# A change to a kernel

A Trainium2 kernel in raw Bass. Each change is traced through the code before it is run; then its result is given, and at the end why.

## The inputs

From the reference program:

~~~python
kernel_name = 'mk_adj_resnorm_d2_adj_128_a2e952'
~~~

The reference program's inputs, by name, type and shape:

~~~text
x: float32 [8192, 128]
adj: float32 [8192, 8192]
L0_gnn_inlayer2: float32 [8192, 256]
L0_gnn_W1: float32 [128, 256]
L0_gnn_w2: float32 [128]
L0_gnn_b2: float32 []
L0_gnn_w3: float32 [128]
L0_gnn_b3: float32 []
L1_gnn_edge_index: int32 [2, 100]
L1_gnn_L: float32 [2, 2]
L1_gnn_mass: float32 [8192]
L1_gnn_evals0: float32 [64]
L1_gnn_evals1: float32 [128]
L1_gnn_diffusion_time: float32 [2, 128]
~~~

## The kernel

This version passes the check below. Parts that the changes do not touch are left out, as marked.

~~~python
import concourse.bass as bass
from concourse import mybir
from contextlib import ExitStack
P = 128
def build(nc, adj, x, in2T, W1, w23, b23, mass_t, evals0, evals1, dt_rows, out):
    fp32, bf16, fp16 = mybir.dt.float32, mybir.dt.bfloat16, mybir.dt.float16
    fp8, u8, u16 = mybir.dt.float8e4, mybir.dt.uint8, mybir.dt.uint16
    ALU, ACT, AX = mybir.AluOpType, mybir.ActivationFunctionType, mybir.AxisListType
    N, C = x.shape
    EMB2 = in2T.shape[0]
    KE = EMB2 // P
    T = N // P
    BT = 8
    BW = BT * P
    NB = T // BT
    NC = NB // 2
    LEAD = 3
    LB = 4
    HB = NB // 2
    Z = 2 * (C + 1)
    ZL = C + 1
    LO = 2.0 ** 11
    ZS = 2.0 ** 6
    YS = 2.0 ** 8
    GS = 2.0 ** -2
    EPS = 1e-5
    SLOPE = 0.01
    EDGE = 0x3F80
    EDGE8 = 1.875
    G = NB
    PI = 8
    NPC = T // PI
    RING = 4
    adjT8 = nc.dram_tensor("adjT8", (T, P, T * P), u8, kind="Internal").ap()
    adj8 = nc.dram_tensor("adj8", (T, P, T * P), u8, kind="Internal").ap()
    adj8_g = adj8.rearrange("t p (g j) -> g t p j", g=G)
    x1_d = nc.dram_tensor("x1_d", (T, P, C), fp32, kind="Internal").ap()
    f2_d = nc.dram_tensor("f2_d", (T, P), fp32, kind="Internal").ap()
    x_t = x.rearrange("(t p) c -> t p c", p=P)
    out_t = out.rearrange("(t p) c -> t p c", p=P)
    adj_t = adj.rearrange("(t p) j -> t p j", p=P)
    ctx = ExitStack()
    with ctx:
        def sb(name, shape, dt):
            return ctx.enter_context(nc.sbuf_tensor(name, shape, dt))
        def sem(name):
            return ctx.enter_context(nc.semaphore(name))
        f2_region = sb("f2_region", [P, N * 4], u8)
        f2row = f2_region[:, :].bitcast(fp32)
        piece_b = f2_region[:, :].rearrange("p (r t j) -> p r t j", r=RING, t=PI)
        piece = f2_region[:, :].bitcast(fp8).rearrange("p (r t j) -> p r t j", r=RING, t=PI)
        z_region = sb("z_region", [P, T * 2 * Z * 2], u8)
        z = z_region[:, :].bitcast(fp16).rearrange("p (t m c) -> p t m c", m=2, c=Z)
# ... lines 54 to 59 left out
        x_all = y_region[:, :].bitcast(fp32).rearrange("p (t c) -> p t c", t=T)
# ... lines 61 to 66 left out
        zt = zt_region[:, :].bitcast(fp32).rearrange("p (m t c) -> p m t c", m=2, t=BT)
# ... lines 68 to 73 left out
        aT_half = sb("aT_half", [P, 2, HB * BW], u8)
        ident = sb("ident", [P, P], bf16)
        prep = m_neg[:, :, :].rearrange("p a b -> p (a b)").bitcast(fp32)
        identf, inv_n, ones, f2T, w1s = (prep[:, 0:P], prep[:, P:2 * P], prep[0:1, 2 * P:3 * P],
                                         prep[0:T, 3 * P:4 * P], prep[:, 4 * P:4 * P + EMB2])
        w23s = sb("w23s", [P, 2], fp32)
        b23s = sb("b23s", [P, 2], fp32)
        v23 = sb("v23", [P, KE, 2], fp32)
        f1 = sb("f1", [P, T], fp32)
        nf1 = sb("nf1", [P, T], fp32)
        f2 = sb("f2", [P, T], fp32)
        top = sb("top", [P, 1], fp32)
        top1 = sb("top1", [1, 1], fp32)
        F2 = sb("F2", [P, 1], fp32)
        tmp_a = sb("tmp_a", [P, T], fp32)
        tmp_b = sb("tmp_b", [P, T], fp32)
        row_pos = sb("row_pos", [P, 2, T], fp32)
        row_neg = sb("row_neg", [P, 2, T], fp32)
        f2s = sb("f2s", [P, T], fp32)
        wj = sb("wj", [P, 2, T], fp32)
# ... lines 94 to 109 left out
        bank = [ctx.enter_context(nc.psum_tensor(f"bank{k}", [P, 512], fp32)) for k in range(8)]
        tp = [bank[4 + k][:, :].bitcast(bf16) for k in range(4)]
        tp_u16 = [bank[4 + k][:, :].bitcast(u16) for k in range(4)]
        tp_hi8 = [bank[4 + k][:, :].bitcast(fp8).rearrange("p (j h) -> p j h", h=2)[:, :, 1] for k in range(4)]
        def acc(ib_par, m):
            return bank[2 * ib_par + m][:, 0:Z]
        weights_loaded, consts_loaded, x_loaded = map(sem, ("weights_loaded", "consts_loaded", "x_loaded"))
        in2_loaded = [sem(f"in2_loaded{k}") for k in range(NB)]
        ident_step, ones_ready = sem("ident_step"), sem("ones_ready")
        v_summed, v_ready, fcol_summed, top_turned, top_spread, f2T_turned, f2T_ready, f2_stored, frow_loaded = map(
            sem, ("v_summed", "v_ready", "fcol_summed", "top_turned", "top_spread", "f2T_turned", "f2T_ready",
                  "f2_stored", "frow_loaded"))
        mean_summed, mean_ready, dve_prep, act_prep = map(sem, ("mean_summed", "mean_ready", "dve_prep", "act_prep"))
        zt_ready = [sem(f"zt_ready{m}") for m in range(2)]
        zhi_ready, zd_ready, zlo_ready = map(sem, ("zhi_ready", "zd_ready", "zlo_ready"))
        adj_loaded = [sem(f"adj_loaded{k}") for k in range(NC)]
        pack_ready = sem("pack_ready")
        pack_stored = [sem(f"pack_stored{k}") for k in range(2)]
# ... lines 128 to 141 left out
        FIN = 13
        FIN3 = 6
        SPEC = 4
        YST = 3
        block = ctx.enter_context(nc.Block())
        def ab(t, shape):
            return t.to_broadcast(shape)
        waits_passed = {n: sem(f"waits_passed_{n}") for n in ("sp", "pool", "dve", "pe")}
        def passed(eng, name):
            eng.sem_inc(waits_passed[name], 1)
        @block.sync
        def _(sp):
            sp.dma_start(w1s[:, :], W1).then_inc(weights_loaded, 16)
            sp.dma_start(w23s[:, :], w23).then_inc(weights_loaded, 16)
            sp.dma_start(b23s[:, :], b23.partition_broadcast(P)).then_inc(weights_loaded, 16)
            for s in range(NB):
                sp.dma_start(in2[:, :, s * BW:(s + 1) * BW],
                             in2T[:, s * BW:(s + 1) * BW].rearrange("(k p) n -> p k n", p=P)
                             ).then_inc(in2_loaded[s], 16)
            sp.dma_start(x_all, x.rearrange("(t p) c -> p t c", p=P)).then_inc(x_loaded, 16)
            def load_adj(ib, c):
                sp.dma_start(stage[:, 2 * c:2 * c + 2, :],
                             adj_t[ib, :, 2 * c * BW:(2 * c + 2) * BW].rearrange("p (b j) -> p b j", b=2)
                             ).then_inc(adj_loaded[c], 16)
            for c in range(NC):
                load_adj(0, c)
            sp.wait_ge(f2T_ready, 1)
            sp.dma_start(f2_d, f2T[:, :]).then_inc(f2_stored, 16)
            sp.wait_ge(f2_stored, 16)
            sp.dma_start(f2row, f2_d.rearrange("t p -> (t p)").partition_broadcast(P)).then_inc(frow_loaded, 16)
            def row_block(ib, last):
                for c in range(NC):
                    sp.wait_ge(label_ready, NB * ib + 2 * c + 2)
                    passed(sp, "sp")
                    sp.wait_ge(pack_ready, NC * ib + c + 1)
                    passed(sp, "sp")
                    if not last:
                        load_adj(ib + 1, c)
                    if c % 2 == 1:
                        sp.dma_start(adj8[ib, :, c // 2 * HB * BW:(c // 2 + 1) * HB * BW], packed[:, c // 2, :]
                                     ).then_inc(pack_stored[c // 2], 16)
# ... lines 183 to 208 left out
            def out_store(ib, par):
                sp.wait_ge(fin3, FIN3 * ib + FIN3)
                passed(sp, "sp")
                sp.dma_start(out_t[ib], x1[:, par, :]).then_inc(out_stored[par], 16)
            def load_slab(ib, k, first):
                if not first:
                    sp.wait_ge(rows_done, ib - RING + 1)
                passed(sp, "sp")
                sp.dma_start(slab_b[:, k, :], adjT8[ib]).then_inc(slab_loaded[k], 16)
            def load_x1(ib, par, first):
                if not first:
                    sp.wait_ge(fin3, FIN3 * (ib - 2) + 2)
                passed(sp, "sp")
                sp.dma_start(xt[:, par, :], x1_d[ib]).then_inc(xr_loaded[par], 16)
# ... lines 223 to 241 left out
        def _(pool):
            pool.memset(ident[:, :], 0.0).then_inc(ident_step, 1)
            pool.memset(identf[:, :], 0.0).then_inc(ident_step, 1)
            pool.memset(inv_n[:, :], 1.0 / N).then_inc(ones_ready, 1)
            pool.memset(ones[:, :], 1.0).then_inc(ones_ready, 1)
            pool.memset(eps[:, :], EPS).then_inc(ones_ready, 1)
            pool.wait_ge(ident_step, 2)
            for m in (ident, identf):
                pool.affine_select(out=m[:, :], in_=m[:, :], compare_op=ALU.not_equal, fill=1.0,
                                   base=0, pattern=[[-1, P]], channel_multiplier=1).then_inc(ident_step, 1)
            pool.dma_start(mass[:, :], mass_t).then_inc(consts_loaded, 16)
            pool.dma_start(ev0[:, :], evals0.partition_broadcast(P)).then_inc(consts_loaded, 16)
            pool.dma_start(ev1[:, :], evals1).then_inc(consts_loaded, 16)
            pool.dma_start(dts[:, :, :], dt_rows.partition_broadcast(P)).then_inc(consts_loaded, 16)
            pool.wait_ge(x_loaded, 16)
            pool.wait_ge(dve_prep, 12)
            for h in range(NB):
                if h >= 1:
                    pool.wait_ge(zlo_ready, 2 * h)
                pool.tensor_tensor(zt[:, 1], x_all[:, h * BT:(h + 1) * BT, :],
                                   wj[:, 1, h * BT:(h + 1) * BT].unsqueeze(2).to_broadcast([P, BT, C]),
                                   ALU.mult).then_inc(zt_ready[1], 1)
            def load_xt(ib, par, first):
                if not first:
                    pool.wait_ge(fin, FIN * (ib - 2) + 9)
                pool.dma_start(xt[:, par, :], x_t[ib]).then_inc(xt_loaded[par], 16)
            def store_x1(ib, par):
                pool.wait_ge(fin, FIN * ib + FIN)
                passed(pool, "pool")
                pool.dma_start(x1_d[ib], x1[:, par, :]).then_inc(x1_stored[par], 16)
            def y_of(ib, par, first=False):
                if not first:
                    pool.wait_ge(y_step, YST * ib)
                pool.wait_ge(fin, FIN * ib + FIN)
                pool.tensor_tensor(ym[:, :], x1[:, par, :], ab(mass[:, bass.ds(ib, 1)], [P, C]), ALU.mult
                                   ).then_inc(y_step, 1)
                pool.wait_ge(y_step, YST * ib + 1)
                pool.tensor_copy(y[:, ib, 0:C], ym[:, :]
                                 ).then_inc(y_step, 1)
                pool.wait_ge(y_step, YST * ib + 2)
                pool.tensor_tensor(y[:, ib, C:2 * C], ym[:, :], y[:, ib, 0:C], ALU.subtract
                                   ).then_inc(y_step, 1)
            pool.wait_ge(zlo_ready, 2 * NB)
            pool.wait_ge(mean_ready, 1)
            def pack(ib, c, first):
                pool.wait_ge(adj_loaded[c], 16 * ib + 16)
                if c % 2 == 0 and not first:
                    pool.wait_ge(pack_stored[c // 2], 16 * ib)
                passed(pool, "pool")
                pool.affine_select(out=packed[:, c // 2, c % 2 * 2 * BW:(c % 2 + 1) * 2 * BW], in_=adj_b[:, c, :],
                                   compare_op=ALU.not_equal, fill=0, base=1, pattern=[[0, 2 * BW]],
                                   channel_multiplier=0).then_inc(pack_ready, 1)
            def row_block(ib, par, first=False):
                pack(ib, 0, False)
                pack(ib, 1, False)
                load_xt(ib, par, first)
                pack(ib, 2, False)
                pack(ib, 3, False)
                store_x1(ib - 1, 1 - par)
                y_of(ib - 1, 1 - par, first)
            for c in range(NC):
                pack(0, c, True)
            load_xt(0, 0, True)
# ... lines 305 to 309 left out
            y_of(T - 1, 1)
        @block.scalar
        def _(act):
            act.wait_ge(f2T_turned, 1)
            act.activation(f2T[:, :], bank[5][0:T, 0:P], ACT.Copy).then_inc(f2T_ready, 1)
            act.wait_ge(dve_prep, 8)
            act.activation(row_pos[:, 0, :], tmp_a[:, :], ACT.Exp, scale=1.0 - SLOPE).then_inc(act_prep, 1)
            act.activation(row_neg[:, 0, :], tmp_b[:, :], ACT.Exp, scale=SLOPE - 1.0).then_inc(act_prep, 1)
            act.activation(wj[:, 0, :], f2s[:, :], ACT.Exp).then_inc(act_prep, 1)
            act.activation(wj[:, 1, :], f2s[:, :], ACT.Exp, scale=SLOPE).then_inc(act_prep, 1)
            act.wait_ge(dve_prep, 10)
            act.activation(e1[:, :], e1[:, :], ACT.Exp, scale=-1.0).then_inc(act_prep, 1)
            def split_high(h, m):
                act.wait_ge(zt_ready[m], h + 1)
                act.activation(z[:, h * BT:(h + 1) * BT, m, 0:C], zt[:, m], ACT.Copy).then_inc(zhi_ready, 1)
            def split_low(h, m):
                act.wait_ge(zd_ready, 2 * h + m + 1)
                act.activation(z[:, h * BT:(h + 1) * BT, m, ZL:ZL + C], zt[:, m], ACT.Copy, scale=LO
                               ).then_inc(zlo_ready, 1)
            def split(h):
                for m in range(2):
                    split_high(h, m)
                for m in range(2):
                    split_low(h, m)
            def bank_out(ib, b, first):
                n = NB * ib + b
                act.wait_ge(transposed, n + 1)
                if not (first and b < 2):
                    act.wait_ge(masks_ready, n - 1)
                if not first and b % HB == 0:
                    act.wait_ge(aT_stored[b // HB], 16 * ib)
                act.activation(labT[:, b % 2, :], tp_u16[b % 4], ACT.Copy).then_inc(labT_ready, 1)
                dst = aT_half[:, b // HB, (b % HB) * BW:(b % HB + 1) * BW].bitcast(fp8)
                act.activation(dst, tp_hi8[b % 4], ACT.Copy, scale=1.0 / EDGE8, saturate=False
                               ).then_inc(aT_ready, 1)
            def store_aT(ib, h):
                act.wait_ge(aT_ready, NB * ib + HB * (h + 1))
                act.dma_start(adjT8[ib, :, h * HB * BW:(h + 1) * HB * BW], aT_half[:, h, :]
                              ).then_inc(aT_stored[h], 16)
            def deviation(ib):
                act.wait_ge(fin, FIN * ib + 11)
                act.activation(sd[:, :], mv[:, 1:2], ACT.Sqrt, bias=eps[:, :]).then_inc(sd_ready, 1)
            def row_block(ib, first):
                for b in range(NB):
                    bank_out(ib, b, first)
                    if b == 0 and not first:
                        store_aT(ib - 1, 1)
                    if b == HB:
                        store_aT(ib, 0)
                    if b == NB - 1 and not first:
                        deviation(ib - 1)
            for h in range(NB):
                split(h)
                if h >= 4:
                    bank_out(0, h - 4, True)
            for b in range(NB - 4, NB):
                bank_out(0, b, True)
                if b == HB:
                    store_aT(0, 0)
            act.wait_ge(ones_ready, 3)
            with act.Fori(1, T) as ib:
                row_block(ib, False)
            store_aT(T - 1, 1)
            deviation(T - 1)
            def group(g, par, first):
                act.wait_ge(piece_used, NPC * g + NPC)
                if not first:
                    act.wait_ge(spec_step, SPEC * g)
                for k in range(4):
                    act.activation(wide_f[0][:, 2 * k:2 * k + 2, :],
                                   bank[4 - 4 * par + k][:, :].rearrange("p (t c) -> p t c", t=2)[:, :, C:2 * C],
                                   ACT.Copy, scale=1.0 / (YS * EDGE8)).then_inc(lo_ready, 1)
                act.wait_ge(e_arg_ready, g + 1)
                act.activation(wide_f[1], wide_f[1], ACT.Exp, scale=-1.0).then_inc(e_ready, 1)
                act.wait_ge(spec_step, SPEC * g + 3)
                act.activation(z2[:, bass.ds(g * BT, BT), 0:C], wide_f[0], ACT.Copy, scale=GS
                               ).then_inc(zh2_ready, 1)
                act.wait_ge(spec_step, SPEC * g + 4)
                act.activation(z2[:, bass.ds(g * BT, BT), C:2 * C], wide_f[2], ACT.Copy, scale=LO
                               ).then_inc(z2_ready, 1)
# ... lines 390 to 394 left out
            def finish(ib, k):
                act.wait_ge(rows_done, ib + 1)
                act.activation(u[:, 0:C], bank[4 + k][:, C:2 * C], ACT.Copy, scale=1.0 / (LO * GS)
                               ).then_inc(lo3_ready, 1)
                act.wait_ge(fin3, FIN3 * ib + 4)
                act.activation(sd[:, :], mv[:, 1:2], ACT.Sqrt, bias=eps[:, :]).then_inc(sd3_ready, 1)
# ... lines 401 to 405 left out
        @block.vector
        def _(dve):
            dve.wait_ge(v_summed, 1)
            dve.tensor_copy(v23[:, :, :], bank[1][:, 0:2 * KE].rearrange("p (k w) -> p k w", k=KE)
                            ).then_inc(v_ready, 1)
            dve.wait_ge(weights_loaded, 48)
            dve.wait_ge(fcol_summed, 1)
            fc = bank[0][:, 0:2 * T].rearrange("p (t w) -> p t w", w=2)
            dve.tensor_scalar(f2[:, :], fc[:, :, 1], b23s[:, 1:2], None, ALU.add).then_inc(dve_prep, 1)
            dve.wait_ge(dve_prep, 1)
            dve.reduce_max(top[:, :], f2[:, :], axis=AX.X).then_inc(dve_prep, 1)
            dve.tensor_scalar(f1[:, :], fc[:, :, 0], b23s[:, 0:1], None, ALU.add).then_inc(dve_prep, 1)
            dve.wait_ge(top_turned, 1)
            dve.reduce_max(top1[:, :], bank[6][0:1, 0:P], axis=AX.X).then_inc(dve_prep, 1)
            dve.wait_ge(top_spread, 1)
            dve.tensor_copy(F2[:, :], bank[7][:, 0:1]).then_inc(dve_prep, 1)
            dve.wait_ge(dve_prep, 5)
            dve.tensor_scalar(tmp_a[:, :], f1[:, :], F2[:, :], 0.0, ALU.add, ALU.min).then_inc(dve_prep, 1)
            dve.tensor_scalar(tmp_b[:, :], f1[:, :], F2[:, :], 0.0, ALU.add, ALU.max).then_inc(dve_prep, 1)
            dve.tensor_scalar(f2s[:, :], f2[:, :], F2[:, :], None, ALU.subtract).then_inc(dve_prep, 1)
            dve.tensor_scalar(nf1[:, :], f1[:, :], -1.0, None, ALU.mult).then_inc(dve_prep, 1)
            dve.wait_ge(consts_loaded, 64)
            dve.tensor_scalar(e1[:, :], dts[:, 1, :], ev1[:, :], None, ALU.mult).then_inc(dve_prep, 1)
            dve.tensor_scalar(mass[:, :], mass[:, :], YS, None, ALU.mult).then_inc(dve_prep, 1)
            dve.wait_ge(act_prep, 4)
            dve.tensor_scalar(wj[:, :, :], wj[:, :, :], ZS, None, ALU.mult).then_inc(dve_prep, 1)
            for r in (row_pos, row_neg):
                dve.tensor_scalar(r[:, 1, :], r[:, 0, :], 1.0 / (ZS * LO), None, ALU.mult).then_inc(dve_prep, 1)
            dve.wait_ge(dve_prep, 14)
            for r in (row_pos, row_neg):
                dve.tensor_scalar(r[:, 0, :], r[:, 0, :], 1.0 / ZS, None, ALU.mult).then_inc(dve_prep, 1)
            for m in range(2):
                dve.tensor_copy(z[:, :, m, C], wj[:, m, :]).then_inc(dve_prep, 1)
            dve.wait_ge(dve_prep, 18)
            for m, d in enumerate((tmp_a, tmp_b)):
                dve.tensor_tensor(d[:, :], wj[:, m, :], z[:, :, m, C], ALU.subtract).then_inc(dve_prep, 1)
            dve.wait_ge(dve_prep, 20)
            for m, d in enumerate((tmp_a, tmp_b)):
                dve.tensor_scalar(z[:, :, m, C + ZL], d[:, :], LO, None, ALU.mult).then_inc(dve_prep, 1)
            dve.wait_ge(x_loaded, 16)
            def table_product(h):
                if h >= 1:
                    dve.wait_ge(zlo_ready, 2 * h - 1)
                dve.tensor_tensor(zt[:, 0], x_all[:, h * BT:(h + 1) * BT, :],
                                  wj[:, 0, h * BT:(h + 1) * BT].unsqueeze(2).to_broadcast([P, BT, C]),
                                  ALU.mult).then_inc(zt_ready[0], 1)
            def table_rest(h, m):
                dve.wait_ge(zhi_ready, 2 * h + m + 1)
                dve.tensor_tensor(zt[:, m], zt[:, m], z[:, h * BT:(h + 1) * BT, m, 0:C], ALU.subtract
                                  ).then_inc(zd_ready, 1)
            def make_label(ib, b, fresh):
                if b % 2 == 0:
                    dve.wait_ge(adj_loaded[b // 2], 16 * ib + 16)
                dve.scalar_tensor_tensor(label[:, b % LB, :], f2row[:, b * BW:(b + 1) * BW], nf1[:, bass.ds(ib, 1)],
                                         adj_hi[:, b, :], ALU.is_gt, ALU.add).then_inc(label_ready, 1)
            def masks(ib, b, fresh):
                n = NB * ib + b
                dve.wait_ge(labT_ready, n + 1)
                if not (fresh and b < 2):
                    dve.wait_ge(multiplied, n - 1)
                dve.tensor_scalar(m_pos[:, b % 2, :], labT[:, b % 2, :], float(EDGE + 1), None, ALU.is_equal)
                dve.tensor_scalar(m_neg[:, b % 2, :], labT[:, b % 2, :], float(EDGE), None, ALU.is_equal
                                  ).then_inc(masks_ready, 1)
# ... lines 469 to 521 left out
            AFTER_MASKS = ((), (0,), (2,), (4,), (6, 7), (9,), (), ())
            AFTER_LABEL = ((), (1,), (3,), (5,), (8,), (10,), (), (11, 12))
            def row_block(ib, par, last, reuse):
                for b in range(NB):
                    masks(ib, b, False)
                    for step in AFTER_MASKS[b]:
                        finish(ib - 1, 1 - par, step, reuse)
                    if b + LEAD < NB:
                        make_label(ib, b + LEAD, False)
                    elif not last:
                        make_label(ib + 1, b + LEAD - NB, False)
                    for step in AFTER_LABEL[b]:
                        finish(ib - 1, 1 - par, step, reuse)
            table_product(0)
            for h in range(NB):
                table_rest(h, 0)
                table_rest(h, 1)
                if h + 1 < NB:
                    table_product(h + 1)
                if h == 3:
                    dve.wait_ge(frow_loaded, 16)
                if h >= 3:
                    make_label(0, h - 3, True)
                if h >= 5:
                    masks(0, h - 5, True)
            dve.wait_ge(mean_summed, 1)
            dve.tensor_copy(xmean[:, :], bank[2][:, 0:C]).then_inc(mean_ready, 1)
            make_label(0, 5, True)
            for b in range(3, NB):
                masks(0, b, True)
                if b + LEAD < NB:
                    make_label(0, b + LEAD, True)
                else:
                    make_label(1, b + LEAD - NB, False)
            row_block(1, 1, False, False)
            row_block(2, 0, False, False)
            row_block(3, 1, False, True)
# ... lines 559 to 628 left out
        def _(pe):
            pe.wait_ge(weights_loaded, 48)
            for k in range(KE):
                last = pe.matmul(bank[1][:, 2 * k:2 * k + 2], w1s[:, k * P:(k + 1) * P], w23s[:, :],
                                 start=True, stop=True)
            last.then_inc(v_summed, 1)
            pe.wait_ge(v_ready, 1)
            for s in range(NB):
                pe.wait_ge(in2_loaded[s], 16)
                for t in range(s * BT, (s + 1) * BT):
                    for k in range(KE):
                        last = pe.matmul(bank[0][:, 2 * t:2 * t + 2], in2[:, k, t * P:(t + 1) * P], v23[:, k, :],
                                         start=(k == 0), stop=(k == KE - 1))
            last.then_inc(fcol_summed, 1)
            pe.wait_ge(ident_step, 4)
            pe.wait_ge(ones_ready, 3)
            pe.wait_ge(dve_prep, 1)
            pe.matmul(bank[5][0:T, 0:P], f2[:, :], identf[:, :], start=True, stop=True).then_inc(f2T_turned, 1)
            pe.wait_ge(dve_prep, 2)
            pe.matmul(bank[6][0:1, 0:P], top[:, :], identf[:, :], start=True, stop=True).then_inc(top_turned, 1)
            pe.wait_ge(dve_prep, 4)
            pe.matmul(bank[7][:, 0:1], ones[:, :], top1[:, :], start=True, stop=True).then_inc(top_spread, 1)
            pe.wait_ge(x_loaded, 16)
            for t in range(T):
                last = pe.matmul(bank[2][:, 0:C], inv_n[:, :], x_all[:, t, :], start=(t == 0), stop=(t == T - 1))
            last.then_inc(mean_summed, 1)
            def transposes(ib, b, fresh):
                n = NB * ib + b
                pe.wait_ge(label_ready, n + 1)
                if not (fresh and b < 4):
                    pe.wait_ge(aT_ready, n - 3)
                for k in range(BT):
                    last = pe.transpose(tp[b % 4][:, k * P:(k + 1) * P], label_t[:, b % LB, k * P:(k + 1) * P],
                                        ident[:, :])
                last.then_inc(transposed, 1)
            def products(ib, b, par, fresh, reuse):
                n = NB * ib + b
                pe.wait_ge(masks_ready, n + 1)
                if fresh:
                    pe.wait_ge(zlo_ready, 2 * b + 2)
                if reuse and b == 0:
                    pe.wait_ge(fin, FIN * ib - 2 * FIN + 4)
                for k in range(BT):
                    t = b * BT + k
                    for m, mask in enumerate((m_pos, m_neg)):
                        last = pe.matmul(acc(par, m), mask[:, b % 2, k * P:(k + 1) * P], z[:, t, m, :],
                                         start=(t == 0), stop=(t == T - 1))
                last.then_inc(multiplied, 1)
            def row_block(ib, par, fresh, last, reuse):
                for b in range(NB):
                    if b + 2 < NB:
                        transposes(ib, b + 2, fresh)
                    elif not last:
                        transposes(ib + 1, b + 2 - NB, False)
                    products(ib, b, par, fresh, reuse)
            pe.wait_ge(f2T_ready, 1)
            pe.wait_ge(dve_prep, 22)
            transposes(0, 0, True)
            transposes(0, 1, True)
            row_block(0, 0, True, False, False)
            row_block(1, 1, False, False, False)
            with pe.Fori(1, T // 2 - 1) as q:
                for par in range(2):
                    row_block(2 * q + par, par, False, False, True)
            row_block(T - 2, 0, False, False, True)
            row_block(T - 1, 1, False, True, True)
            def group(g, par, first):
                if first and par == 0:
                    pe.wait_ge(aT_ready, NB * T)
# ... lines 698 to 740 left out
def kernel(**inputs):
# ... lines 742 to 748 left out
    laid_out = {
        "adj": a["adj"],
        "x": a["x"],
        "in2T": a["L0_gnn_inlayer2"].T,
        "W1": a["L0_gnn_W1"],
        "w23": np.stack([a["L0_gnn_w2"], a["L0_gnn_w3"]], axis=1),
        "b23": np.stack([a["L0_gnn_b2"], a["L0_gnn_b3"]]).reshape(2),
        "mass_t": a["L1_gnn_mass"].reshape(n // P, P).T,
        "evals0": a["L1_gnn_evals0"],
        "evals1": a["L1_gnn_evals1"].reshape(P, 1),
# ... lines 759 to 761 left out
    for name, v in laid_out.items():
        v = np.ascontiguousarray(v)
        arrays[f"in_{name}"] = v
        args.append(nc.dram_tensor(f"in_{name}", v.shape, mb.dt.from_np(v.dtype), kind="ExternalInput").ap())
    out = nc.dram_tensor("out_0", a["x"].shape, mb.dt.float32, kind="ExternalOutput").ap()
# ... lines 767 to 770 left out
~~~

## The check

Each version is built for the chip and then run in the instruction-level simulator with its race detector on. The run must end, and the outputs must be finite and agree with the reference within bounds. A version can fail by a data race, a semaphore race, a deadlock, NaN or inf, wrong values, a read of memory that it has not written, or a refusal by the build. The simulator fills memory that was never written with NaN and refuses most reads of bytes that still belong to an earlier tile.

## Change 1, to the kernel above

~~~diff
--- before.py
+++ after.py
@@ -2,7 +2,7 @@
 from concourse import mybir
 from contextlib import ExitStack
 P = 128
-def build(nc, adj, x, in2T, W1, w23, b23, mass_t, evals0, evals1, dt_rows, out):
+def build(nc, adj, x, in2T, W1, w32, b32, mass_t, evals0, evals1, dt_rows, out):
     fp32, bf16, fp16 = mybir.dt.float32, mybir.dt.bfloat16, mybir.dt.float16
     fp8, u8, u16 = mybir.dt.float8e4, mybir.dt.uint8, mybir.dt.uint16
     ALU, ACT, AX = mybir.AluOpType, mybir.ActivationFunctionType, mybir.AxisListType
@@ -13,6 +13,8 @@
     BT = 8
     BW = BT * P
     NB = T // BT
+    FW = 512
+    FC = N // FW
     NC = NB // 2
     LEAD = 3
     LB = 4
@@ -35,7 +37,7 @@
     adj8 = nc.dram_tensor("adj8", (T, P, T * P), u8, kind="Internal").ap()
     adj8_g = adj8.rearrange("t p (g j) -> g t p j", g=G)
     x1_d = nc.dram_tensor("x1_d", (T, P, C), fp32, kind="Internal").ap()
-    f2_d = nc.dram_tensor("f2_d", (T, P), fp32, kind="Internal").ap()
+    f_d = nc.dram_tensor("f_d", (2, N), fp32, kind="Internal").ap()
     x_t = x.rearrange("(t p) c -> t p c", p=P)
     out_t = out.rearrange("(t p) c -> t p c", p=P)
     adj_t = adj.rearrange("(t p) j -> t p j", p=P)
@@ -47,6 +49,7 @@
             return ctx.enter_context(nc.semaphore(name))
         f2_region = sb("f2_region", [P, N * 4], u8)
         f2row = f2_region[:, :].bitcast(fp32)
+        f_rows = f2row[0:2, :]
         piece_b = f2_region[:, :].rearrange("p (r t j) -> p r t j", r=RING, t=PI)
         piece = f2_region[:, :].bitcast(fp8).rearrange("p (r t j) -> p r t j", r=RING, t=PI)
         z_region = sb("z_region", [P, T * 2 * Z * 2], u8)
@@ -74,15 +77,14 @@
         aT_half = sb("aT_half", [P, 2, HB * BW], u8)
         ident = sb("ident", [P, P], bf16)
         prep = m_neg[:, :, :].rearrange("p a b -> p (a b)").bitcast(fp32)
-        identf, inv_n, ones, f2T, w1s = (prep[:, 0:P], prep[:, P:2 * P], prep[0:1, 2 * P:3 * P],
-                                         prep[0:T, 3 * P:4 * P], prep[:, 4 * P:4 * P + EMB2])
-        w23s = sb("w23s", [P, 2], fp32)
-        b23s = sb("b23s", [P, 2], fp32)
-        v23 = sb("v23", [P, KE, 2], fp32)
-        f1 = sb("f1", [P, T], fp32)
+        identf, ones, w1s = prep[:, 0:P], prep[0:1, P:2 * P], prep[:, 4 * P:4 * P + EMB2]
+        fT = prep[0:T, 2 * P:4 * P].rearrange("t (r p) -> t r p", r=2)
+        inv_n = sb("inv_n", [P, P], fp32)
+        w32s = sb("w32s", [P, 2], fp32)
+        b32s = sb("b32s", [2, 1], fp32)
+        v32 = sb("v32", [P, KE, 2], fp32)
         nf1 = sb("nf1", [P, T], fp32)
-        f2 = sb("f2", [P, T], fp32)
-        top = sb("top", [P, 1], fp32)
+        tops = sb("tops", [1, FC], fp32)
         top1 = sb("top1", [1, 1], fp32)
         F2 = sb("F2", [P, 1], fp32)
         tmp_a = sb("tmp_a", [P, T], fp32)
@@ -111,17 +113,19 @@
         tp = [bank[4 + k][:, :].bitcast(bf16) for k in range(4)]
         tp_u16 = [bank[4 + k][:, :].bitcast(u16) for k in range(4)]
         tp_hi8 = [bank[4 + k][:, :].bitcast(fp8).rearrange("p (j h) -> p j h", h=2)[:, :, 1] for k in range(4)]
+        f_bank = [bank[k][0:2, :] for k in (0, 2, 3)]
         def acc(ib_par, m):
             return bank[2 * ib_par + m][:, 0:Z]
         weights_loaded, consts_loaded, x_loaded = map(sem, ("weights_loaded", "consts_loaded", "x_loaded"))
         in2_loaded = [sem(f"in2_loaded{k}") for k in range(NB)]
         ident_step, ones_ready = sem("ident_step"), sem("ones_ready")
-        v_summed, v_ready, fcol_summed, top_turned, top_spread, f2T_turned, f2T_ready, f2_stored, frow_loaded = map(
-            sem, ("v_summed", "v_ready", "fcol_summed", "top_turned", "top_spread", "f2T_turned", "f2T_ready",
-                  "f2_stored", "frow_loaded"))
+        v_summed, v_ready, f_summed, f_rows_ready, top_step, top_spread, f_stored, fT_loaded, f_turned = map(
+            sem, ("v_summed", "v_ready", "f_summed", "f_rows_ready", "top_step", "top_spread", "f_stored",
+                  "fT_loaded", "f_turned"))
+        f2_spread, spread_by_act, spread_by_dve = map(sem, ("f2_spread", "spread_by_act", "spread_by_dve"))
         mean_summed, mean_ready, dve_prep, act_prep = map(sem, ("mean_summed", "mean_ready", "dve_prep", "act_prep"))
         zt_ready = [sem(f"zt_ready{m}") for m in range(2)]
-        zhi_ready, zd_ready, zlo_ready = map(sem, ("zhi_ready", "zd_ready", "zlo_ready"))
+        zhi_ready, zlo_ready = sem("zhi_ready"), sem("zlo_ready")
         adj_loaded = [sem(f"adj_loaded{k}") for k in range(NC)]
         pack_ready = sem("pack_ready")
         pack_stored = [sem(f"pack_stored{k}") for k in range(2)]
@@ -152,8 +156,8 @@
         @block.sync
         def _(sp):
             sp.dma_start(w1s[:, :], W1).then_inc(weights_loaded, 16)
-            sp.dma_start(w23s[:, :], w23).then_inc(weights_loaded, 16)
-            sp.dma_start(b23s[:, :], b23.partition_broadcast(P)).then_inc(weights_loaded, 16)
+            sp.dma_start(w32s[:, :], w32).then_inc(weights_loaded, 16)
+            sp.dma_start(b32s[:, :], b32).then_inc(weights_loaded, 16)
             for s in range(NB):
                 sp.dma_start(in2[:, :, s * BW:(s + 1) * BW],
                              in2T[:, s * BW:(s + 1) * BW].rearrange("(k p) n -> p k n", p=P)
@@ -165,10 +169,6 @@
                              ).then_inc(adj_loaded[c], 16)
             for c in range(NC):
                 load_adj(0, c)
-            sp.wait_ge(f2T_ready, 1)
-            sp.dma_start(f2_d, f2T[:, :]).then_inc(f2_stored, 16)
-            sp.wait_ge(f2_stored, 16)
-            sp.dma_start(f2row, f2_d.rearrange("t p -> (t p)").partition_broadcast(P)).then_inc(frow_loaded, 16)
             def row_block(ib, last):
                 for c in range(NC):
                     sp.wait_ge(label_ready, NB * ib + 2 * c + 2)
@@ -254,13 +254,14 @@
             pool.dma_start(ev1[:, :], evals1).then_inc(consts_loaded, 16)
             pool.dma_start(dts[:, :, :], dt_rows.partition_broadcast(P)).then_inc(consts_loaded, 16)
             pool.wait_ge(x_loaded, 16)
-            pool.wait_ge(dve_prep, 12)
+            pool.wait_ge(dve_prep, 6)
             for h in range(NB):
-                if h >= 1:
-                    pool.wait_ge(zlo_ready, 2 * h)
-                pool.tensor_tensor(zt[:, 1], x_all[:, h * BT:(h + 1) * BT, :],
-                                   wj[:, 1, h * BT:(h + 1) * BT].unsqueeze(2).to_broadcast([P, BT, C]),
-                                   ALU.mult).then_inc(zt_ready[1], 1)
+                for m in range(2):
+                    if h >= 1:
+                        pool.wait_ge(zlo_ready, 2 * h + m - 1)
+                    pool.tensor_tensor(zt[:, m], x_all[:, h * BT:(h + 1) * BT, :],
+                                       wj[:, m, h * BT:(h + 1) * BT].unsqueeze(2).to_broadcast([P, BT, C]),
+                                       ALU.mult).then_inc(zt_ready[m], 1)
             def load_xt(ib, par, first):
                 if not first:
                     pool.wait_ge(fin, FIN * (ib - 2) + 9)
@@ -282,7 +283,6 @@
                 pool.tensor_tensor(y[:, ib, C:2 * C], ym[:, :], y[:, ib, 0:C], ALU.subtract
                                    ).then_inc(y_step, 1)
             pool.wait_ge(zlo_ready, 2 * NB)
-            pool.wait_ge(mean_ready, 1)
             def pack(ib, c, first):
                 pool.wait_ge(adj_loaded[c], 16 * ib + 16)
                 if c % 2 == 0 and not first:
@@ -298,6 +298,8 @@
                 pack(ib, 2, False)
                 pack(ib, 3, False)
                 store_x1(ib - 1, 1 - par)
+                if first:
+                    pool.wait_ge(mean_ready, 1)
                 y_of(ib - 1, 1 - par, first)
             for c in range(NC):
                 pack(0, c, True)
@@ -310,27 +312,30 @@
             y_of(T - 1, 1)
         @block.scalar
         def _(act):
-            act.wait_ge(f2T_turned, 1)
-            act.activation(f2T[:, :], bank[5][0:T, 0:P], ACT.Copy).then_inc(f2T_ready, 1)
-            act.wait_ge(dve_prep, 8)
+            act.wait_ge(f_rows_ready, FC)
+            act.dma_start(f_d, f_rows).then_inc(f_stored, 16)
+            act.wait_ge(f_stored, 16)
+            act.dma_start(fT, f_d.rearrange("r (t p) -> t r p", p=P)).then_inc(fT_loaded, 16)
+            def spread(s):
+                act.wait_ge(f2_spread, s + 1)
+                act.activation(f2row[:, s * FW:(s + 1) * FW], bank[4 + s % 4][:, :], ACT.Copy
+                               ).then_inc(spread_by_act, 1)
+            for s in range(4):
+                spread(s)
+            act.wait_ge(dve_prep, 2)
+            act.activation(wj[:, 0, :], f2s[:, :], ACT.Exp).then_inc(act_prep, 1)
+            act.activation(wj[:, 1, :], f2s[:, :], ACT.Exp, scale=SLOPE).then_inc(act_prep, 1)
+            act.wait_ge(dve_prep, 4)
             act.activation(row_pos[:, 0, :], tmp_a[:, :], ACT.Exp, scale=1.0 - SLOPE).then_inc(act_prep, 1)
             act.activation(row_neg[:, 0, :], tmp_b[:, :], ACT.Exp, scale=SLOPE - 1.0).then_inc(act_prep, 1)
-            act.activation(wj[:, 0, :], f2s[:, :], ACT.Exp).then_inc(act_prep, 1)
-            act.activation(wj[:, 1, :], f2s[:, :], ACT.Exp, scale=SLOPE).then_inc(act_prep, 1)
-            act.wait_ge(dve_prep, 10)
+            act.wait_ge(dve_prep, 7)
             act.activation(e1[:, :], e1[:, :], ACT.Exp, scale=-1.0).then_inc(act_prep, 1)
+            for s in range(FC - 4, FC):
+                spread(s)
             def split_high(h, m):
                 act.wait_ge(zt_ready[m], h + 1)
-                act.activation(z[:, h * BT:(h + 1) * BT, m, 0:C], zt[:, m], ACT.Copy).then_inc(zhi_ready, 1)
-            def split_low(h, m):
-                act.wait_ge(zd_ready, 2 * h + m + 1)
-                act.activation(z[:, h * BT:(h + 1) * BT, m, ZL:ZL + C], zt[:, m], ACT.Copy, scale=LO
-                               ).then_inc(zlo_ready, 1)
-            def split(h):
-                for m in range(2):
-                    split_high(h, m)
-                for m in range(2):
-                    split_low(h, m)
+                act.activation(z[:, h * BT:(h + 1) * BT, m, 0:C], zt[:, m], ACT.Copy, scale=1.0 / LO
+                               ).then_inc(zhi_ready, 1)
             def bank_out(ib, b, first):
                 n = NB * ib + b
                 act.wait_ge(transposed, n + 1)
@@ -359,13 +364,13 @@
                     if b == NB - 1 and not first:
                         deviation(ib - 1)
             for h in range(NB):
-                split(h)
-                if h >= 4:
-                    bank_out(0, h - 4, True)
-            for b in range(NB - 4, NB):
-                bank_out(0, b, True)
-                if b == HB:
+                for m in range(2):
+                    split_high(h, m)
+                if h >= 1:
+                    bank_out(0, h - 1, True)
+                if h == HB + 1:
                     store_aT(0, 0)
+            bank_out(0, NB - 1, True)
             act.wait_ge(ones_ready, 3)
             with act.Fori(1, T) as ib:
                 row_block(ib, False)
@@ -406,53 +411,60 @@
         @block.vector
         def _(dve):
             dve.wait_ge(v_summed, 1)
-            dve.tensor_copy(v23[:, :, :], bank[1][:, 0:2 * KE].rearrange("p (k w) -> p k w", k=KE)
+            dve.tensor_copy(v32[:, :, :], bank[1][:, 0:2 * KE].rearrange("p (k w) -> p k w", k=KE)
                             ).then_inc(v_ready, 1)
             dve.wait_ge(weights_loaded, 48)
-            dve.wait_ge(fcol_summed, 1)
-            fc = bank[0][:, 0:2 * T].rearrange("p (t w) -> p t w", w=2)
-            dve.tensor_scalar(f2[:, :], fc[:, :, 1], b23s[:, 1:2], None, ALU.add).then_inc(dve_prep, 1)
+            def chunk_top(s):
+                dve.wait_ge(f_rows_ready, s + 1)
+                dve.reduce_max(tops[:, s:s + 1], f_rows[0:1, s * FW:(s + 1) * FW], axis=AX.X).then_inc(top_step, 1)
+            for s in range(FC):
+                dve.wait_ge(f_summed, s + 1)
+                dve.tensor_scalar(f_rows[:, s * FW:(s + 1) * FW], f_bank[s % 3], b32s[:, :], None, ALU.add
+                                  ).then_inc(f_rows_ready, 1)
+                if s >= 1:
+                    chunk_top(s - 1)
+            chunk_top(FC - 1)
+            dve.wait_ge(top_step, FC)
+            dve.reduce_max(top1[:, :], tops[:, :], axis=AX.X).then_inc(top_step, 1)
+            dve.wait_ge(top_spread, 1)
+            dve.tensor_copy(F2[:, :], bank[1][:, 2 * KE:2 * KE + 1]).then_inc(dve_prep, 1)
             dve.wait_ge(dve_prep, 1)
-            dve.reduce_max(top[:, :], f2[:, :], axis=AX.X).then_inc(dve_prep, 1)
-            dve.tensor_scalar(f1[:, :], fc[:, :, 0], b23s[:, 0:1], None, ALU.add).then_inc(dve_prep, 1)
-            dve.wait_ge(top_turned, 1)
-            dve.reduce_max(top1[:, :], bank[6][0:1, 0:P], axis=AX.X).then_inc(dve_prep, 1)
-            dve.wait_ge(top_spread, 1)
-            dve.tensor_copy(F2[:, :], bank[7][:, 0:1]).then_inc(dve_prep, 1)
-            dve.wait_ge(dve_prep, 5)
-            dve.tensor_scalar(tmp_a[:, :], f1[:, :], F2[:, :], 0.0, ALU.add, ALU.min).then_inc(dve_prep, 1)
-            dve.tensor_scalar(tmp_b[:, :], f1[:, :], F2[:, :], 0.0, ALU.add, ALU.max).then_inc(dve_prep, 1)
-            dve.tensor_scalar(f2s[:, :], f2[:, :], F2[:, :], None, ALU.subtract).then_inc(dve_prep, 1)
-            dve.tensor_scalar(nf1[:, :], f1[:, :], -1.0, None, ALU.mult).then_inc(dve_prep, 1)
+            dve.wait_ge(f_turned, 1)
+            f2, f1 = bank[3][:, 0:T], bank[3][:, T:2 * T]
+            dve.tensor_scalar(f2s[:, :], f2, F2[:, :], None, ALU.subtract).then_inc(dve_prep, 1)
+            dve.tensor_scalar(tmp_a[:, :], f1, F2[:, :], 0.0, ALU.add, ALU.min).then_inc(dve_prep, 1)
+            dve.tensor_scalar(tmp_b[:, :], f1, F2[:, :], 0.0, ALU.add, ALU.max).then_inc(dve_prep, 1)
+            dve.tensor_scalar(nf1[:, :], f1, -1.0, None, ALU.mult).then_inc(dve_prep, 1)
+            def spread(s):
+                dve.wait_ge(f2_spread, s + 1)
+                dve.tensor_copy(f2row[:, s * FW:(s + 1) * FW], bank[4 + s % 4][:, :]).then_inc(spread_by_dve, 1)
+            for s in range(4, 8):
+                spread(s)
+            dve.wait_ge(act_prep, 2)
+            dve.tensor_scalar(wj[:, :, :], wj[:, :, :], ZS * LO, None, ALU.mult).then_inc(dve_prep, 1)
             dve.wait_ge(consts_loaded, 64)
             dve.tensor_scalar(e1[:, :], dts[:, 1, :], ev1[:, :], None, ALU.mult).then_inc(dve_prep, 1)
             dve.tensor_scalar(mass[:, :], mass[:, :], YS, None, ALU.mult).then_inc(dve_prep, 1)
+            dve.wait_ge(dve_prep, 6)
+            for m in range(2):
+                dve.tensor_scalar(z[:, :, m, C], wj[:, m, :], 1.0 / LO, None, ALU.mult).then_inc(dve_prep, 1)
+            dve.wait_ge(dve_prep, 10)
+            for m in range(2):
+                dve.scalar_tensor_tensor(z[:, :, m, C + ZL], z[:, :, m, C], -LO, wj[:, m, :], ALU.mult, ALU.add
+                                         ).then_inc(dve_prep, 1)
+            for s in range(8, FC - 4):
+                spread(s)
             dve.wait_ge(act_prep, 4)
-            dve.tensor_scalar(wj[:, :, :], wj[:, :, :], ZS, None, ALU.mult).then_inc(dve_prep, 1)
             for r in (row_pos, row_neg):
                 dve.tensor_scalar(r[:, 1, :], r[:, 0, :], 1.0 / (ZS * LO), None, ALU.mult).then_inc(dve_prep, 1)
             dve.wait_ge(dve_prep, 14)
             for r in (row_pos, row_neg):
                 dve.tensor_scalar(r[:, 0, :], r[:, 0, :], 1.0 / ZS, None, ALU.mult).then_inc(dve_prep, 1)
-            for m in range(2):
-                dve.tensor_copy(z[:, :, m, C], wj[:, m, :]).then_inc(dve_prep, 1)
-            dve.wait_ge(dve_prep, 18)
-            for m, d in enumerate((tmp_a, tmp_b)):
-                dve.tensor_tensor(d[:, :], wj[:, m, :], z[:, :, m, C], ALU.subtract).then_inc(dve_prep, 1)
-            dve.wait_ge(dve_prep, 20)
-            for m, d in enumerate((tmp_a, tmp_b)):
-                dve.tensor_scalar(z[:, :, m, C + ZL], d[:, :], LO, None, ALU.mult).then_inc(dve_prep, 1)
-            dve.wait_ge(x_loaded, 16)
-            def table_product(h):
-                if h >= 1:
-                    dve.wait_ge(zlo_ready, 2 * h - 1)
-                dve.tensor_tensor(zt[:, 0], x_all[:, h * BT:(h + 1) * BT, :],
-                                  wj[:, 0, h * BT:(h + 1) * BT].unsqueeze(2).to_broadcast([P, BT, C]),
-                                  ALU.mult).then_inc(zt_ready[0], 1)
-            def table_rest(h, m):
+            def table_low(h, m):
                 dve.wait_ge(zhi_ready, 2 * h + m + 1)
-                dve.tensor_tensor(zt[:, m], zt[:, m], z[:, h * BT:(h + 1) * BT, m, 0:C], ALU.subtract
-                                  ).then_inc(zd_ready, 1)
+                dve.scalar_tensor_tensor(z[:, h * BT:(h + 1) * BT, m, ZL:ZL + C],
+                                         z[:, h * BT:(h + 1) * BT, m, 0:C], -LO, zt[:, m], ALU.mult, ALU.add
+                                         ).then_inc(zlo_ready, 1)
             def make_label(ib, b, fresh):
                 if b % 2 == 0:
                     dve.wait_ge(adj_loaded[b // 2], 16 * ib + 16)
@@ -532,27 +544,24 @@
                         make_label(ib + 1, b + LEAD - NB, False)
                     for step in AFTER_LABEL[b]:
                         finish(ib - 1, 1 - par, step, reuse)
-            table_product(0)
+            dve.wait_ge(spread_by_dve, FC - 8)
+            dve.wait_ge(spread_by_act, 4)
+            make_label(0, 0, True)
             for h in range(NB):
-                table_rest(h, 0)
-                table_rest(h, 1)
+                table_low(h, 0)
+                table_low(h, 1)
                 if h + 1 < NB:
-                    table_product(h + 1)
-                if h == 3:
-                    dve.wait_ge(frow_loaded, 16)
-                if h >= 3:
-                    make_label(0, h - 3, True)
-                if h >= 5:
-                    masks(0, h - 5, True)
+                    if h + 1 == 2:
+                        dve.wait_ge(spread_by_act, 8)
+                    make_label(0, h + 1, True)
+                if h >= 1:
+                    masks(0, h - 1, True)
+            masks(0, NB - 1, True)
+            make_label(1, 0, False)
             dve.wait_ge(mean_summed, 1)
             dve.tensor_copy(xmean[:, :], bank[2][:, 0:C]).then_inc(mean_ready, 1)
-            make_label(0, 5, True)
-            for b in range(3, NB):
-                masks(0, b, True)
-                if b + LEAD < NB:
-                    make_label(0, b + LEAD, True)
-                else:
-                    make_label(1, b + LEAD - NB, False)
+            for b in range(1, LEAD):
+                make_label(1, b, False)
             row_block(1, 1, False, False)
             row_block(2, 0, False, False)
             row_block(3, 1, False, True)
@@ -629,29 +638,42 @@
         def _(pe):
             pe.wait_ge(weights_loaded, 48)
             for k in range(KE):
-                last = pe.matmul(bank[1][:, 2 * k:2 * k + 2], w1s[:, k * P:(k + 1) * P], w23s[:, :],
+                last = pe.matmul(bank[1][:, 2 * k:2 * k + 2], w1s[:, k * P:(k + 1) * P], w32s[:, :],
                                  start=True, stop=True)
             last.then_inc(v_summed, 1)
             pe.wait_ge(v_ready, 1)
-            for s in range(NB):
-                pe.wait_ge(in2_loaded[s], 16)
-                for t in range(s * BT, (s + 1) * BT):
-                    for k in range(KE):
-                        last = pe.matmul(bank[0][:, 2 * t:2 * t + 2], in2[:, k, t * P:(t + 1) * P], v23[:, k, :],
-                                         start=(k == 0), stop=(k == KE - 1))
-            last.then_inc(fcol_summed, 1)
+            for s in range(FC):
+                pe.wait_ge(in2_loaded[s * FW // BW], 16)
+                if s >= 3:
+                    pe.wait_ge(f_rows_ready, s - 2)
+                for k in range(KE):
+                    last = pe.matmul(f_bank[s % 3], v32[:, k, :], in2[:, k, s * FW:(s + 1) * FW],
+                                     start=(k == 0), stop=(k == KE - 1))
+                last.then_inc(f_summed, 1)
             pe.wait_ge(ident_step, 4)
             pe.wait_ge(ones_ready, 3)
-            pe.wait_ge(dve_prep, 1)
-            pe.matmul(bank[5][0:T, 0:P], f2[:, :], identf[:, :], start=True, stop=True).then_inc(f2T_turned, 1)
-            pe.wait_ge(dve_prep, 2)
-            pe.matmul(bank[6][0:1, 0:P], top[:, :], identf[:, :], start=True, stop=True).then_inc(top_turned, 1)
-            pe.wait_ge(dve_prep, 4)
-            pe.matmul(bank[7][:, 0:1], ones[:, :], top1[:, :], start=True, stop=True).then_inc(top_spread, 1)
-            pe.wait_ge(x_loaded, 16)
-            for t in range(T):
-                last = pe.matmul(bank[2][:, 0:C], inv_n[:, :], x_all[:, t, :], start=(t == 0), stop=(t == T - 1))
-            last.then_inc(mean_summed, 1)
+            pe.wait_ge(top_step, FC + 1)
+            pe.matmul(bank[1][:, 2 * KE:2 * KE + 1], ones[:, :], top1[:, :], start=True, stop=True
+                      ).then_inc(top_spread, 1)
+            def spread(s):
+                if 4 <= s < 8:
+                    pe.wait_ge(spread_by_act, s - 3)
+                elif s >= 8:
+                    pe.wait_ge(spread_by_dve, s - 7)
+                pe.matmul(bank[4 + s % 4][:, :], ones[:, :], f_rows[0:1, s * FW:(s + 1) * FW],
+                          start=True, stop=True).then_inc(f2_spread, 1)
+            for s in range(4):
+                spread(s)
+            pe.wait_ge(fT_loaded, 16)
+            for w in range(2):
+                last = pe.matmul(bank[3][:, w * T:(w + 1) * T], fT[:, w, :], identf[0:T, 0:T], start=True, stop=True)
+            last.then_inc(f_turned, 1)
+            for s in range(4, FC):
+                spread(s)
+            def mean(ts):
+                for t in ts:
+                    last = pe.matmul(bank[2][:, 0:C], inv_n[:, :], x_all[:, t, :], start=(t == 0), stop=(t == T - 1))
+                return last
             def transposes(ib, b, fresh):
                 n = NB * ib + b
                 pe.wait_ge(label_ready, n + 1)
@@ -674,24 +696,33 @@
                         last = pe.matmul(acc(par, m), mask[:, b % 2, k * P:(k + 1) * P], z[:, t, m, :],
                                          start=(t == 0), stop=(t == T - 1))
                 last.then_inc(multiplied, 1)
-            def row_block(ib, par, fresh, last, reuse):
+            def row_block(ib, par, last, reuse):
                 for b in range(NB):
                     if b + 2 < NB:
-                        transposes(ib, b + 2, fresh)
+                        transposes(ib, b + 2, False)
                     elif not last:
                         transposes(ib + 1, b + 2 - NB, False)
-                    products(ib, b, par, fresh, reuse)
-            pe.wait_ge(f2T_ready, 1)
-            pe.wait_ge(dve_prep, 22)
+                    products(ib, b, par, False, reuse)
+            pe.wait_ge(spread_by_act, 8)
+            pe.wait_ge(spread_by_dve, FC - 8)
+            pe.wait_ge(x_loaded, 16)
             transposes(0, 0, True)
             transposes(0, 1, True)
-            row_block(0, 0, True, False, False)
-            row_block(1, 1, False, False, False)
+            for b in range(NB):
+                last = mean(range(b * BT, (b + 1) * BT))
+                if b == NB - 1:
+                    last.then_inc(mean_summed, 1)
+                if b + 2 < NB:
+                    transposes(0, b + 2, True)
+                products(0, b, 0, True, False)
+            transposes(1, 0, False)
+            transposes(1, 1, False)
+            row_block(1, 1, False, False)
             with pe.Fori(1, T // 2 - 1) as q:
                 for par in range(2):
-                    row_block(2 * q + par, par, False, False, True)
-            row_block(T - 2, 0, False, False, True)
-            row_block(T - 1, 1, False, True, True)
+                    row_block(2 * q + par, par, False, True)
+            row_block(T - 2, 0, False, True)
+            row_block(T - 1, 1, True, True)
             def group(g, par, first):
                 if first and par == 0:
                     pe.wait_ge(aT_ready, NB * T)
@@ -751,8 +782,8 @@
         "x": a["x"],
         "in2T": a["L0_gnn_inlayer2"].T,
         "W1": a["L0_gnn_W1"],
-        "w23": np.stack([a["L0_gnn_w2"], a["L0_gnn_w3"]], axis=1),
-        "b23": np.stack([a["L0_gnn_b2"], a["L0_gnn_b3"]]).reshape(2),
+        "w32": np.stack([a["L0_gnn_w3"], a["L0_gnn_w2"]], axis=1),
+        "b32": np.stack([a["L0_gnn_b3"], a["L0_gnn_b2"]]).reshape(2, 1),
         "mass_t": a["L1_gnn_mass"].reshape(n // P, P).T,
         "evals0": a["L1_gnn_evals0"],
         "evals1": a["L1_gnn_evals1"].reshape(P, 1),
~~~

### Trace

1. Hunks, in order.
 - Signature: `w23/b23` become `w32/b32`. `FW=512` and `FC=N//FW` are added. `AFTER_MASKS` has 8 entries, so NB=8, T=64, N=8192, FC=16.
 - DRAM: `f2_d` becomes `f_d` (2,N). `f_rows` is rows 0 and 1 of `f2row`.
 - `prep` (inside `m_neg`) now holds `identf, ones, w1s, fT`. `inv_n` is its own tensor; `f1, f2, top` go, `tops` arrives.
 - `f_bank` is banks 0, 2, 3. New semaphores; `zd_ready` is gone.
 - SP: DMAs renamed, the f2 store and broadcast removed.
 - Pool: waits `dve_prep` 6, writes both `zt` halves; the `mean_ready` wait moves.
 - ACT: DMAs of `f_d` and `fT`, eight `spread`s, exps reordered, `split_high` scaled, schedule changed.
 - DVE: f rows, tops, spreads, z columns, `table_low`, new label order.
 - PE: f rows, spreads, f turn, mean woven into row 0.
 - Host: stacks swapped.

2. Shapes. `f_bank[s % 3]` is [2,512] fp32, one full bank. Stationary `v32[:, k, :]` is [128,2] and moving in2 is [128,512]. The in2 index `s*FW//BW` is s//2: 0 at s=0, 7 at s=15. Chunk 3 reuses bank 0 and waits `f_rows_ready` 1, chunk 0's read; chunk 15 waits 13, chunk 12's. Each bank has been read before it is rewritten.

3. Row order. Row 0 comes from w3 and `b32[0]`=b3, formerly column 1, named f2. `fT[t,r,p]` is turned by `fT[:, w, :]` ([64,128]) against `identf[0:64,0:64]` into [128,64] at columns w*T of bank 3. So `bank[3][:, 0:T]` is f2 and `T:2T` is f1, as named. The second `start=True` clears written-bits, not data; the Trainium skill (PSUM page) says so, and nothing accumulates there. Bank 3's last chunk, s=14, was read before `top_step` reached 17, which PE awaited.

4. Does anything overwrite `f_rows` while it is still read? ACT's store waits `f_rows_ready` 16, and its own `spread(0)` follows `f_stored` 16. DVE's `spread(4)` follows `f_turned`, hence `fT_loaded`, hence the finished store. PE's first spread waits `top_step` 17, after all `chunk_top` reads. Chunk s of row 0 is read by PE's matmul s, and its overwriter waits `f2_spread` s+1. Of PE's spread matmuls only its own reads each chunk, so with the waits above all readers come before the writer.

5. Spread banks 4..7. PE s=4..7 wait `spread_by_act` 1..4. s=8..11 wait `spread_by_dve` 1..4 (chunks 4..7). s=12..15 wait 5..8 (chunks 8..11). ACT takes 0..3 and 12..15, DVE 4..11. Totals are 8 and 8, matching PE's waits of 8 and `FC - 8` before the transposes reuse these banks.

6. `dve_prep` counts: F2 1, f2s 2, tmp_a 3, tmp_b 4, nf1 5, wj 6, e1 7, mass 8, z C columns 9-10, low columns 11-12, `r[1]` 13-14, `r[0]` 15-16. ACT waits 2 for f2s, 4 for tmp_a/b, 7 for e1; Pool waits 6 for wj. `act_prep`: wj 1-2, rows 3-4, matching DVE's waits of 2 and 4. PE's old wait of 22 is gone: `products` when fresh waits `zlo_ready` 2b+2, raised by DVE instructions queued after the z column writes, and ScalarE/VectorE queues are strict FIFO per the skill's PSUM page.
 Mass is 8, yet Pool now waits only 6. Its printed reader is `y_of`, after `zlo_ready` 16 and `mean_ready`, both raised later by DVE. Covered.
 `r[0]` has no later `dve_prep` wait; the reader, `finish`, is left out. `nf1` (5) is covered by DVE's waits of 6 and 10.

7. Startup deadlock? ACT spreads 0..3, then needs `dve_prep` 2. DVE needs `top_spread` and `f_turned`; PE gives `f_turned` after spread 3 and `fT_loaded`, which ACT issued before its spreads. DVE spreads 4..7 need only ACT's 1..4. DVE then needs `act_prep` 2, which follows f2s. ACT's chunk 12 needs `dve_prep` 7, and PE's 12 needs DVE's chunk 8; DVE reaches both. No cycle.

8. z values. wj carries ZS*LO, so zt does too. `split_high` scales by 1/LO; the low part is `-LO*hi + zt`, which equals the former LO*(zt/LO - hi). Columns C and C+ZL follow the same form. Pool rewrites `zt[:, m]` for h after `zlo_ready` 2h+m-1: h=1 m=0 waits 1, h=7 m=1 waits 14. Each is `table_low(h-1, m)`, which itself waited on ACT's read. Good.

9. Labels. Label 0 reads chunks 0,1 and label 1 chunks 2,3, after `spread_by_act` 4; labels 2..5 read DVE's chunks 4..11 after `spread_by_dve` 8; labels 6,7 read 12..15 after `spread_by_act` 8. With LB=4, label 4 (h=3) reuses slot 0: `masks(0,0)`, at h=1, waited `labT_ready` 1, hence transposes 0. Label 8, after `masks(0,7)`, needs transposes 4, long done.

10. Row 0 cycle check. At h DVE does table_low(h), label h+1, masks(h-1). masks(h-1) needs `bank_out(0,h-1)`, issued by ACT after split_high(h), which needs only table_low(h-1). At h=4, bank_out(0,3) needs transposes 3, which PE reaches after products(0,0): label 4 was made at h=3 when counted as label index 4.
 Correction: transposes(0,3) needs `label_ready` 4, label index 3, made at h=2. products(0,0) needs masks 1, from h=1. masks(0,3), at h=4, needs `multiplied` 2; products(0,1) needs masks 2 (h=2). At the end, masks(0,7) needs `multiplied` 6; products(0,5) follows transposes(0,7), needing label index 7, made at h=6. transposes(1,0) follow products(0,7) and label(1,0). The chain moves.

11. Mean in bank 2 runs between products in banks 0 and 1, so `start` clears nothing of theirs. DVE's `xmean` read waits `mean_summed`; PE's next bank-2 write, products(1,0), waits `masks_ready` 9, which DVE raises after that read. `y` overwrites x_all only in `y_of`, where the first call waits `mean_ready`, assuming row 1 passes first=True (call left out). Whether `packed` or `xt` share those bytes is left out too.

12. `m_neg` holds identf, ones, fT. The first masks follow `transposed` 1, and matmuls complete in order, so PE's reads are over. `inv_n`, read during row 0, was moved out of it. That move was needed and is present. SBUF: +512 for inv_n, -512 for f1/f2, tens of bytes otherwise.

13. Weighing. No fault is found. The riskiest new access is the mean reading x_all and `inv_n` late, inside row 0; the `mean_ready` wait before the first `y_of` and the separate `inv_n` close it. The residual risk sits in left-out aliases. The forecast is that the version passes.

Verdict before the run: it passes the check (chance of passing: 86 in 100).

### Result

The version passed the check.

## Why change 1 passed

A near version failed with a data race:

~~~text
RaceCondition: Single-core race (core 0)
READ(wj) without proper synchronization with prior op WRITE(wj) which is DVE instruction #44, but this READ is only synchronized with DVE instructions through #36.
Prior Instruction I-1104 : DVE TensorScalarPtr wait:S[act_prep]>=2 out=[dt.float32@wj_set:[[128, 128], [1, 128]]] in=[dt.float32@wj_set:[[128, 128], [1, 128]], 131072] op0=AluOpType.mult reverse0=False op1=AluOpType.bypass reverse1=False apply_transpose=False is_tensor_scalar_addr=False is_scalar_tensor_tensor=False is_tensor_tensor_scan=False negate_second_output=False  update:S[dve_prep]++1
[cut]
~~~

From that version to this one:

~~~diff
--- before.py
+++ after.py
@@ -446,4 +446,5 @@
             dve.tensor_scalar(e1[:, :], dts[:, 1, :], ev1[:, :], None, ALU.mult).then_inc(dve_prep, 1)
             dve.tensor_scalar(mass[:, :], mass[:, :], YS, None, ALU.mult).then_inc(dve_prep, 1)
+            dve.wait_ge(dve_prep, 6)
             for m in range(2):
                 dve.tensor_scalar(z[:, :, m, C], wj[:, m, :], 1.0 / LO, None, ALU.mult).then_inc(dve_prep, 1)
~~~

The place that could most easily have broken is the same-engine hand-over of `wj` on DVE. The instruction `dve.tensor_scalar(wj[:, :, :], wj[:, :, :], ZS * LO, ...)` raises `dve_prep` to 6. After two more instructions, on `e1` and `mass`, `z[:, :, m, C]` is written from `wj[:, m, :]` on the same queue. Issue order alone does not satisfy the race detector. The Trainium skill (Vector engine page) says the engine's own pipeline flush does not make a same-engine read after write safe; it measured stale reads between consecutive instructions, and there one instruction in between removed them.

The line that keeps it right is `dve.wait_ge(dve_prep, 6)`: F2, f2s, tmp_a, tmp_b, nf1 and the `wj` scaling are the first six increments, so the wait covers that write.

The near version lacks exactly this line. Its message names the pair's writer, DVE `#44`, with `wait:S[act_prep]>=2`, in and out both `wj_set`, `update:S[dve_prep]++1`: the `wj` scaling. The reader was synchronized only through `#36`. The reading instruction itself is cut; it is likely the first `z[:, :, m, C]` write, m=0. The later `dve.wait_ge(dve_prep, 10)` comes after these reads and cannot order them. The other hand-overs checked have their own counts: Pool waits 6 before reading `wj`, and ACT waits 2 and 4.

On a chip. No chip run of this version is shown, and a pass in the simulator leaves that open.

The trace in hindsight. The forecast was right, but the deciding line was named only as cover for `nf1`. Step 6 counted `wj` as 6 and named Pool's wait, yet never tested DVE's own read of `wj` for the z columns, which `dve.wait_ge(dve_prep, 6)` closes. Step 13's "riskiest new access" was the late mean read, not this one.

Step 10's "label 4 was made at h=3 when counted as label index 4" was replaced by its own correction: transposes(0,3) needs label index 3, made at h=2.

Step 11 rested on left-out lines, the `y_of` call with first=True and the aliases of `packed` and `xt`; step 6 left `finish` open. The pass settles these for the simulator only.

To carry over. When a change moves a producer and its reader closer on one Vector queue, count the semaphore up to the producer and find a wait that covers it, or an explicit drain, before the reader; queue order does not replace it.
